# A change to a kernel

A Trainium2 kernel in raw Bass. Each change is traced through the code before it is run; then its result is given, and at the end why.

## The kernel

This version passes the check below. Parts that the changes do not touch are left out, as marked.

~~~python
from contextlib import ExitStack
import numpy as np
import concourse.bass as bass
from concourse import mybir
F32 = mybir.dt.float32
F32R = mybir.dt.float32r
F16 = mybir.dt.float16
BF16 = mybir.dt.bfloat16
I32 = mybir.dt.int32
ALU = mybir.AluOpType
ACT = mybir.ActivationFunctionType
AX_X = mybir.AxisListType.X
RMAX = bass.bass_isa.ReduceOp.max
P = 128
BEFORE_MAX = 38
EPS = 1e-5
X_SCALE = 2048.0
# ... lines 18 to 23 stand in the diff
    def link(self, engine, instruction):
        instruction.then_inc(self.sem, 1)
        self.n += 1
        engine.wait_ge(self.sem, self.base + self.n)
def some(value):
    return not isinstance(value, int) or value > 0
def build(nc, x, w_attn, b_attn, w_proj, b_proj, ln_scale, ln_bias, gate_w, Wg, Wu, Wd, sWg, sWu, sWd, rope, out):
    NTOK, C = x.shape
# ... lines 32 to 35 left out
    HD = C // H
# ... lines 37 to 40 left out
    E = Wg.shape[0]
    HID = Wg.shape[2]
    TILES = NTOK // P
    BLOCKS = (2 * NTOK + E * (P - 1)) // P
    BLOCKS += BLOCKS % 2
    CC, HC = C // P, HID // P
    WG, WU, WD = 0, 2 * CC * HID, 4 * CC * HID
    SLOT = 4 * CC * HID + 2 * HC * C
    def scratch(name, shape, dt):
        return nc.dram_tensor(name, shape, dt, kind="Internal").ap()
    x1_d = scratch("x1_d", (NTOK, C), F32)
    xhl_d = scratch("xhl_d", (NTOK + P, 2 * C), F16)
    tok_d = scratch("tok_d", (P * BLOCKS, 2), I32)
    xv = x.rearrange("(b t p) c -> b p t c", t=NT, p=P)
    x1v = x1_d.rearrange("(b j t p) c -> b j p t c", j=2, t=2, p=P)
    xhlv = xhl_d[0:NTOK].rearrange("(b j t p) c -> b j p t c", j=2, t=2, p=P)
    with ExitStack() as ctx:
        def sb(name, shape, dt):
            return ctx.enter_context(nc.sbuf_tensor(name, shape, dt))
# ... lines 60 to 73 left out
        one = sb("one", [P, 1], F32)
# ... lines 75 to 95 left out
        wal = sb_a("wal", [P, 2, 3 * C], F32R)
        wp = sb_a("wp", [P, 2, C], F32)
# ... lines 98 to 103 left out
        rope_t = early[:, 9 * C:15 * C].rearrange("p (a k n) -> p a k n", a=2, k=3)
        x_in = sb_a("x_in", [P, 2, NT, C], F32)
        xn = sb_a("xn", [P, NT, C], F32)
# ... lines 107 to 112 left out
        qkh = sb_a("qkh", [P, 4, T], F16)
        qkl = sb_a("qkl", [P, 4, T], F16)
        q_op = sb_a("q_op", [P, H // 2, T], F16)
        k_op = sb_a("k_op", [P, H, T], F16)
# ... lines 117 to 121 left out
        y = sb_a("y", [P, 2, C], F32)
        y_t = sb_a("y_t", [P, 2, 2, P], F32)
        xres = sb_a("xres", [P, NT, C], F32)
        x1 = sb_a("x1", [P, 2, 2, C], F32)
        st6b = sb_a("st6b", [P, 2, 6], F32)
        mvb = sb_a("mvb", [P, 2, 2], F32)
        rstdb = sb_a("rstdb", [P, 2], F32)
        xf = sb_a("xf", [P, 2, C], F32)
        xhl = sb_a("xhl", [P, 2, 2, 2, C], F16)
# ... lines 131 to 143 stand in the diff
        xtl = spare[:, 4 * 4 * 2 * C:4 * 4 * 2 * C + 2 * 2 * 2 * CC * P].rearrange(
            "p (a t c n) -> p a t c n", a=2, t=2, c=2 * CC)
        zero_h = sb("zero_h", [P, 2 * C], F16)
        ones_b = sb("ones_b", [P, P], BF16)
# ... lines 148 to 159 left out
        iota_b = sb("iota_b", [1, BLOCKS], F32)
        incl = sb("incl", [P, E, TILES], F32)
        zeros = sb("zeros", [P, TILES], F32)
        nblk = sb("nblk", [P, 4, E], F32)
        slot_f = sb("slot_f", [P, 2, TILES], F32)
        slot_i = sb("slot_i", [P, 2, TILES], I32)
        row_i = sb("row_i", [P, 3, 2, TILES], I32)
        dest_i = sb("dest_i", [P, TILES, 2], I32)
        tok_w = sb("tok_w", [P, TILES, 2, 2], I32)
        tok_rows = sb("tok_rows", [P, BLOCKS, 2], I32)
        no_tok = sb("no_tok", [P, BLOCKS, 2], I32)
        row_w = sb("row_w", [P, BLOCKS], F32)
# ... lines 172 to 181 stand in the diff
        ps_r = bank[6:8]
        names = ("k_zeroed const_in w_in x_in0 x_in1 res_in ops0 ops1 ops2 ops3 "
                 "pool_const attn_w qk_topped biascols scales_done "
                 "xn_done shift_done xnT_in xh_done xl_done qk_in qkh_done qkl_done v_in v_done "
                 "s_in max_done m_in m_done t_in exp_done sel_done pv_in o_done "
# ... lines 187 to 197 stand in the diff
        ops_in = [S[f"ops{g}"] for g in range(4)]
        x_loaded = [S["x_in0"], S["x_in1"]]
        x1_stored = [S["x1_out0"], S["x1_out1"]]
        xhl_stored = [S["xhl_out0"], S["xhl_out1"]]
# ... lines 202 to 224 left out
        def batches(engine, body, link=None, links=0):
            full = dict(cur=True, prev=True, prev2=True, nxt=True, nxt2=True)
# ... lines 227 to 229 left out
            before = link.n if link else 0
            with engine.Fori(0, LOOPS) as i:
                if link:
                    link.base = i * links
                body(2 * i + 3, 1, **full)
                body(2 * i + 4, 0, **full)
            if link:
                assert link.n - before == links, link.n - before
                link.base, link.n = 0, before + LOOPS * links
            body(NB - 3, 1, **full)
            body(NB - 2, 0, **{**full, "nxt2": False})
# ... lines 241 to 247 stand in the diff
        lrow_loaded = [S[f"lrow_in{k}"] for k in range(4)]
        LQ = TILES // 4
        LOGITS_END = LQ // 2
# ... lines 251 to 254 left out
        N_SH = TILES
        N_ALL = TILES + BLOCKS
        def shared_blocks(engine, body, beside=None, first=None, second=None, middle=None, link=None, links=0):
            for n in range(4):
                body(n, n % 2, n // 2, n > 0, True)
            with engine.Fori(2, LOGITS_END // 2) as i:
# ... lines 261 to 266 left out
            before = link.n if link else 0
            with engine.Fori(0, E // 2) as i:
                if link:
                    link.base = i * links
# ... lines 271 to 274 left out
            if link:
                assert link.n - before == links, link.n - before
                link.base, link.n = 0, before + E // 2 * links
# ... lines 278 to 282 left out
            with engine.Fori(0, E // 2 - 1) as i:
# ... lines 284 to 288 left out
            for k in range(4):
                n = TILES - 4 + k
                body(n, n % 2, n // 2, True, False)
                if second:
                    for m in pieces[k]:
# ... lines 294 to 305 stand in the diff
                                                   None, ALU.bitwise_and))
            link.link(dve, nc.vector.reciprocal(inv[:, r], top[:, r]))
            link.link(dve, nc.vector.tensor_scalar(wsc[:, r], inv[:, r], 2.0 ** 14, None, ALU.mult))
        def scale_columns(dve, link, r):
            power_scale(dve, link, r)
            nc.vector.tensor_scalar(silu_s[:, r:r + 1], top[:, r, 0:1], 2.0 ** -25, None, ALU.mult)
            nc.vector.tensor_scalar(h_s[:, r:r + 1], inv[:, r, 0:1], 2.0 ** -28, None, ALU.mult)
            link.link(dve, nc.vector.scalar_tensor_tensor(out=y_s[:, r:r + 1], in0=top[:, r, 0:1],
                                                          scalar=2.0 ** -11, in1=top[:, r, 1:2],
                                                          op0=ALU.mult, op1=ALU.mult))
            link.link(dve, nc.vector.tensor_tensor(y_s[:, r:r + 1], y_s[:, r:r + 1], top[:, r, 2:3], ALU.mult))
            nc.vector.tensor_copy(wsc[:, r, 3:4], wsc[:, r, 0:1]).then_inc(S["wlo_done" if r == 0 else "top_in"], 1)
        MATS = ((WG, CC * HID), (WU, CC * HID), (WD, HC * C))
        block = ctx.enter_context(nc.Block())
        @block.sync
        def _(sp):
            def load_x(b, par):
                sp.dma_start(x_in[:, par], xv[b]).then_inc(x_loaded[par], 16)
            def load_group(n, g):
                j = g // 2
                sp.wait_ge(S["qkl_done"], 4 * n + 2 * j + 2)
                sp.sem_inc(S["sp_passed"], 1)
                if some(4 * UN * n + UN * (g + 1) - 4 * UN):
                    sp.wait_ge(S["t_in"], 4 * UN * n + UN * (g + 1) - 4 * UN)
                    sp.sem_inc(S["sp_passed"], 1)
# ... lines 331 to 341 left out
            sp.dma_start(wa[0:1, 2, :], b_attn.unsqueeze(0)).then_inc(S["w_in"], 16)
            sp.dma_start(cs[:], rope.unsqueeze(0).broadcast_to([P, 2, 256])).then_inc(S["w_in"], 16)
            load_x(0, 0)
            load_x(1, 1)
            sp.dma_start(bvb[:], b_attn[2 * C:].unsqueeze(0).broadcast_to([P, C])).then_inc(S["const_in"], 16)
            sp.dma_start(bpb[:], b_proj.unsqueeze(0).broadcast_to([P, C])).then_inc(S["const_in"], 16)
# ... lines 348 to 351 left out
            sp.dma_start(gate_t[:], gate_w).then_inc(S["misc_in"], 16)
            sp.dma_start(lns[:, 0], ln_scale).then_inc(S["misc_in"], 16)
            sp.dma_start(lns[:, 1], ln_bias).then_inc(S["misc_in"], 16)
            sp.wait_ge(S["scales_done"], 1)
            for k, (src, n) in enumerate(((sWg, HID), (sWu, HID), (sWd, C))):
                sp.dma_start(shared_raw[:, k * CC * HID:(k + 1) * CC * HID].rearrange("p (c n) -> p c n", n=n),
                             src.rearrange("(c p) n -> p c n", p=P)).then_inc(S["shw_in"], 16)
            def store_half(b, j):
                sp.wait_ge(S["lo_done"], 2 * b + j + 1)
                sp.sem_inc(S["sp_passed"], 1)
# ... lines 362 to 364 left out
            def body(b, par, cur, prev, prev2, nxt, nxt2):
                if nxt2:
                    sp.wait_ge(S["xn_done"], b + 1)
                    sp.sem_inc(S["sp_passed"], 1)
                    load_x(b + 2, par)
                if prev:
                    if some(2 * (b - 1)):
                        sp.wait_ge(S["x1_done"], 2 * (b - 1))
                        sp.sem_inc(S["sp_passed"], 1)
                    sp.dma_start(xres[:], xv[b - 1]).then_inc(S["res_in"], 16)
                if cur:
                    load_group(b, 2)
                if prev2:
                    store_half(b - 2, 1)
                if cur:
                    load_group(b, 3)
                if nxt:
                    load_group(b + 1, 0)
                    load_group(b + 1, 1)
                if prev:
                    store_half(b - 1, 0)
                if not cur:
                    store_half(b - 1, 1)
# ... lines 388 to 391 left out
            def rows(n, par):
                if some(n - 1):
                    sp.wait_ge(S["xT_in"], n - 1)
                    sp.sem_inc(S["sp_passed"], 1)
                sp.dma_start(xrow[:, par], xhl_d[bass.ds(n * P, P), :]).then_inc(row_loaded[par], 16)
            def residual_rows(n, par):
                if some(n - 1):
                    sp.wait_ge(S["y_out"], n - 1)
                    sp.sem_inc(S["sp_passed"], 1)
                sp.dma_start(x1t[:, par], x1_d[bass.ds(n * P, P), :]).then_inc(x1_loaded[par], 16)
            def logit_rows(q, buf):
                if some(2 * q - 6):
                    sp.wait_ge(S["lxT_in"], 2 * q - 6)
                    sp.sem_inc(S["sp_passed"], 1)
# ... lines 406 to 414 left out
            sp.wait_ge(S["bconst"], 1)
            sp.dma_start(tok_d.rearrange("(p n) o -> p (n o)", p=P), no_tok[:].rearrange("p n o -> p (n o)")
                         ).then_inc(S["zero_st"], 16)
            sp.dma_start(xhl_d[NTOK:, :], zero_h[:]).then_inc(S["spare_st"], 16)
            sp.dma_start(out[NTOK:, :], zero_h[:].bitcast(F32)).then_inc(S["spare_st"], 16)
            def body(n, par, half, prev, with_logits):
                if not isinstance(n, int) or n < TILES - 2:
                    rows(n + 2, par)
                if not isinstance(n, int) or n < TILES - 1:
                    residual_rows(n + 1, 1 - par)
                if prev:
                    sp.wait_ge(S["y_out"], n)
                    sp.sem_inc(S["sp_passed"], 1)
                    sp.dma_start(out[bass.ds((n - 1) * P, P), :], ysb[:, 1 - par]).then_inc(y_stored[1 - par], 16)
                if with_logits:
                    logit_rows(2 * n + 4, 2 * par)
                    logit_rows(2 * n + 5, 2 * par + 1)
            def load_matrix(e, k):
                if some(48 * e + 16 * k):
                    sp.wait_ge(S["w_exp"], 48 * e + 16 * k)
                    sp.sem_inc(S["sp_passed"], 1)
# ... lines 436 to 438 left out
                sp.dma_start(dst.rearrange("p o (c n) -> p (o c) n", n=w.shape[2]), w).then_inc(S["w_exp"], 16)
# ... lines 440 to 460 left out
            for n in range(TILES - 4, TILES):
                if n == TILES - 1:
                    sp.wait_ge(scattered[0], 16 * TILES)
                    sp.wait_ge(scattered[1], 16 * TILES)
                    sp.dma_start(tok_rows[:].rearrange("p n o -> p (n o)"), tok_d.rearrange("(p n) o -> p (n o)", p=P)
                                 ).then_inc(S["rows_in"], 16)
                body(n, n % 2, 0, True, False)
            n = TILES - 1
            sp.wait_ge(S["y_out"], n + 1)
            sp.dma_start(out[n * P:(n + 1) * P, :], ysb[:, n % 2]).then_inc(y_stored[n % 2], 16)
        @block.gpsimd
        def _(pool):
# ... lines 473 to 484 left out
            nc.gpsimd.affine_select(out=mask[:], in_=mask[:], compare_op=ALU.is_ge, fill=MASKED, base=0,
                                    pattern=[[-1, P]], channel_multiplier=1).then_inc(S["pool_const"], 1)
# ... lines 487 to 490 left out
            nc.gpsimd.affine_select(out=k_sel, in_=k_sel, compare_op=ALU.not_equal, fill=-SHIFT_UNIT, base=0,
                                    pattern=[[0, NG], [-1, GH], [0, T]],
                                    channel_multiplier=1).then_inc(S["pool_const"], 1)
            pool.wait_ge(S["pool_const"], 5)
            def input_rstd(n):
                pool.wait_ge(S["var_done"], n + 1)
                pool.sem_inc(S["pool_passed"], 1)
# ... lines 498 to 502 left out
            def residual_rstd(bp, j):
                pool.wait_ge(S["varb_done"], 2 * bp + j + 1)
                pool.sem_inc(S["pool_passed"], 1)
                nc.gpsimd.tensor_tensor(rstdb[:], mvb[:, :, 1], neghalf[:, 0:2],
                                        ALU.pow).then_inc(S["rstdb_done"], 1)
            def select(G, u, half):
                pool.wait_ge(S["exp_done"], UN * G + u + 1)
                pool.sem_inc(S["pool_passed"], 1)
# ... lines 511 to 517 left out
                nc.gpsimd.affine_select(out=v, in_=v, compare_op=ALU.is_ge, fill=0.0, base=0, pattern=pat,
                                        channel_multiplier=-1).then_inc(S["sel_done"], 1)
            def body(b, par, cur, prev, prev2, nxt, nxt2):
                for g in range(NG):
                    G = 4 * b + g
                    has1 = (cur or g < 1) and (prev or g >= 1)
                    has2 = (cur or g < 2) and (prev or g >= 2)
                    for s in range(UN):
                        if s >= LAG - UN and has1:
                            select(G - 1, s + UN - LAG, (g - 1) % 2)
                        elif s < LAG - UN and has2:
                            select(G - 2, s + 2 * UN - LAG, g % 2)
                        if prev:
                            for t in range(NT):
                                if (g, s) == X_BIAS[t]:
                                    if t == 0:
                                        pool.wait_ge(S["const_in"], 48)
                                        pool.wait_ge(S["res_in"], 16 * b)
                                        pool.sem_inc(S["pool_passed"], 1)
                                    last = nc.gpsimd.tensor_tensor(xres[:, t], xres[:, t], bpb[:], ALU.add)
                                    if t == NT - 1:
                                        last.then_inc(S["xb_done"], 1)
                        if nxt2:
                            if (g, s) == RSTD:
                                input_rstd(b + 2)
                        for j, bp, there in layernorm_of(b, prev, prev2):
                            if there and (g, s) == RSTD_B[j]:
                                residual_rstd(bp, j)
                        if not cur and (g, s) == PREP_TOP:
                            pool.wait_ge(S["gprep"], 1)
                            nc.gpsimd.partition_all_reduce(top[:, 1:3, :], top[:, 1:3, :], P, RMAX
                                                           ).then_inc(S["topped"], 1)
                if not cur:
                    residual_rstd(b - 1, 1)
# ... lines 552 to 558 left out
            nc.gpsimd.iota(no_tok[:, :, 0], [[0, BLOCKS]], base=NTOK, channel_multiplier=1).then_inc(S["bconst"], 1)
            nc.gpsimd.memset(ones_b[:], 1.0)
            nc.gpsimd.memset(zeros[:], 0.0)
            nc.gpsimd.iota(iota_e[:], [[1, E]], base=0, channel_multiplier=0, allow_small_or_imprecise_dtypes=True)
            nc.gpsimd.iota(iota_j[:], [[P, TILES]], base=0, channel_multiplier=0,
                           allow_small_or_imprecise_dtypes=True)
            for k in range(2):
                nc.gpsimd.iota(tok_w[:, :, k, 0], [[P, TILES]], base=0, channel_multiplier=1)
# ... lines 567 to 572 stand in the diff
            pool.wait_ge(S["route_var"], 1)
            nc.gpsimd.tensor_tensor(rvar[:, 1], rvar[:, 0], rhalf[:], ALU.pow).then_inc(S["route_rstd"], 1)
            pool.wait_ge(S["zero_st"], 16)
            pool.wait_ge(S["slots_done"], 1)
            pool.wait_ge(S["weights_done"], 1)
            def scatter(t, par, i):
                if some(32 * i):
                    pool.wait_ge(scattered[par], 32 * i)
                    pool.sem_inc(S["pool_passed"], 1)
                nc.gpsimd.tensor_copy(to_col[:, par], dest_i[:, bass.ds(t, 1), :].rearrange("p o k -> p (o k)"))
                nc.gpsimd.tensor_copy(tw_col[:, par], tok_w[:, bass.ds(t, 1)].rearrange("p o k w -> p (o k w)")
                                      ).then_inc(S["scol"], 1)
                pool.wait_ge(S["scol"], t + 1)
                pool.sem_inc(S["pool_passed"], 1)
                for k in range(2):
                    pool.indirect_dma_start(
                        out=tok_d, out_offset=bass.IndirectOffsetOnAxis(ap=to_col[:, par, k:k + 1], axis=0),
                        in_=tw_col[:, par, 2 * k:2 * k + 2], in_offset=None).then_inc(scattered[par], 16)
            for par in range(2):
                scatter(par, par, 0)
            with pool.Fori(1, BEFORE_MAX // 2) as i:
                for par in range(2):
                    scatter(2 * i + par, par, i)
            pool.wait_ge(S["wmax_done"], 3 * E)
            nc.gpsimd.partition_all_reduce(top[:, 0, 0:3], run3[:], P, RMAX).then_inc(S["topped"], 1)
            with pool.Fori(BEFORE_MAX // 2, TILES // 2) as i:
                for par in range(2):
# ... lines 600 to 643 stand in the diff
                if t == 0:
                    act.wait_ge(S["shift_done"], n + 1)
                    if some(2 * n):
                        act.wait_ge(S["xnT_in"], 2 * n)
                last = nc.scalar.activation(xn[:, t], x_in[:, par, t], ACT.Identity, bias=shift[:, t:t + 1],
                                            scale=rstd[:, t:t + 1])
# ... lines 650 to 675 left out
            def exponentials(G, u, half):
# ... lines 677 to 679 left out
                nc.scalar.activation(prob[:, half, u, :], ps_t[u % 2][:], ACT.Exp,
                                     scale=exp_scale[:]).then_inc(S["exp_done"], 1)
# ... lines 682 to 687 left out
            def body(b, par, cur, prev, prev2, nxt, nxt2):
                for g in range(NG):
# ... lines 690 to 692 left out
                    for s in range(UN):
                        if s == M_ROWS and has1:
                            act.wait_ge(S["m_in"], G)
                            pair = 2 * ((g - 1) % 4)
                            nc.scalar.activation(
                                q_op[96:96 + GH, pair:pair + 2, :],
                                ps_m[0:GH, :].unsqueeze(1).broadcast_to([GH, 2, T]),
                                ACT.Copy, scale=1.0 / SHIFT_UNIT).then_inc(S["m_done"], 1)
# ... lines 701 to 734 left out
                        if not cur and (g, s) in PREP_HIGH:
# ... lines 736 to 738 left out
                            nc.scalar.activation(wsh[:, off:off + n], shared_raw[:, off // 2:off // 2 + n], ACT.Copy,
                                                 scale=wsc[:, 1, m:m + 1]).then_inc(S["shsplit_done"], 1)
# ... lines 741 to 748 left out
            def silu(n, par, r):
                act.wait_ge(S["g_in"], n + 1)
                if some(n - 1):
                    act.wait_ge(S["h_done"], n - 1)
                nc.scalar.activation(sg[:, par], ps_g[:], ACT.Silu, scale=silu_s[:, r:r + 1]
                                     ).then_inc(S["sg_done"], 1)
# ... lines 755 to 759 left out
            def shared(n, par, half, prev, with_logits):
                if prev:
                    high(n - 1)
                silu(n, par, 1)
# ... lines 764 to 766 left out
            def second(e, k):
                off, n = MATS[k]
                act.wait_ge(S["wlo_done"], 3 * e + 1)
                nc.scalar.activation(wbuf[:, bass.ds(e * SLOT + off, n)],
                                     wraw[:, bass.ds(e + 1, 1), off // 2:off // 2 + n],
                                     ACT.Copy, scale=wsc[:, 0, k:k + 1]).then_inc(S["whi_done"], 1)
# ... lines 773 to 776 left out
                    nc.scalar.activation(m12[:, 3], m12[:, 2], ACT.Exp).then_inc(S["exp_out"], 1)
            shared_blocks(act, shared, beside, second=second)
            high(N_SH - 1)
# ... lines 780 to 800 stand in the diff
            def stats(n, par, j):
                if j == 0:
                    dve.wait_ge(x_loaded[par], 8 * n + 16 - 8 * par)
# ... lines 804 to 809 left out
            def variance(n):
                dve.wait_ge(S["stats_taken"], n + 1)
                dve.sem_inc(S["dve_passed"], 1)
# ... lines 813 to 815 left out
                nc.vector.tensor_scalar(mv[:, :, 1], mv[:, :, 1], EPS, None,
                                        ALU.add).then_inc(S["var_done"], 1)
            def input_shift(n):
                dve.wait_ge(S["rstd_done"], n + 1)
                nc.vector.scalar_tensor_tensor(out=shift[:], in0=mv[:, :, 0], scalar=-1.0, in1=rstd[:],
                                               op0=ALU.mult, op1=ALU.mult).then_inc(S["shift_done"], 1)
# ... lines 822 to 825 left out
            def qk_low(n, i, src=ps_q):
                dve.wait_ge(S["qkh_done"], 4 * n + i + 1)
                nc.vector.scalar_tensor_tensor(out=qkl[:, i, :], in0=src[:], scalar=bcol[:, i:i + 1],
                                               in1=qkh[:, i, :], op0=ALU.add,
# ... lines 830 to 917 left out
            def divide(bp, q):
# ... lines 919 to 924 left out
                nc.vector.tensor_tensor(y[:, q % 2].rearrange("p (h d) -> p h d", d=HD), ov[:, :, 0:HD],
                                        rec[:, q % 2].unsqueeze(2).broadcast_to([P, H, HD]),
                                        ALU.mult).then_inc(S["y_done"], 1)
# ... lines 928 to 941 left out
            def residual_variance(bp, j):
                dve.wait_ge(S["x1_taken"], 2 * bp + j + 1)
                dve.sem_inc(S["dve_passed"], 1)
# ... lines 945 to 948 left out
                nc.vector.tensor_scalar(mvb[:, :, 1], mvb[:, :, 1], EPS, None,
                                        ALU.add).then_inc(S["varb_done"], 1)
# ... lines 951 to 965 left out
            def prepare_maxima():
                dve.wait_ge(S["shw_in"], 48)
                dve.wait_ge(S["misc_in"], 48)
# ... lines 969 to 992 left out
            def prepare_low(m):
                off, n = MATS[m]
                dve.wait_ge(S["shsplit_done"], m + 1)
                nc.vector.scalar_tensor_tensor(out=wsh[:, off + n:off + 2 * n],
                                               in0=shared_raw[:, off // 2:off // 2 + n],
                                               scalar=wsc[:, 1, m:m + 1], in1=wsh[:, off:off + n],
                                               op0=ALU.mult, op1=ALU.subtract).then_inc(S["gprep"], 1)
# ... lines 1000 to 1057 left out
            def step(instruction):
                link.link(dve, instruction)
# ... lines 1060 to 1078 left out
            def choose():
                V.tensor_tensor(sel[:], oh[:, 0], oh[:, 1], ALU.add).then_inc(S["sel_ready"], 1)
                step(V.tensor_tensor(tmp[:], lg[:], per_tile(m12[:, 0]), ALU.subtract))
                V.tensor_tensor(m12[:, 2], m12[:, 1], m12[:, 0], ALU.subtract).then_inc(S["exp_in"], 1)
            def weigh():
# ... lines 1084 to 1090 left out
                V.tensor_tensor(tok_w[:, :, 0, 1].bitcast(F32), rw[:, 1], rw[:, 0], ALU.mult)
                V.tensor_tensor(tok_w[:, :, 1, 1].bitcast(F32), rw[:, 2], rw[:, 0], ALU.mult
                                ).then_inc(S["weights_done"], 1)
            def count():
                dve.wait_ge(S["ranks_in"], 1)
                totals = ps_r[1][:].rearrange("p (t e) -> p e t", e=E)
                for e in range(E):
                    last = V.tensor_tensor_scan(out=incl[:, e], data0=totals[:, e], data1=zeros[:], initial=0.0,
                                                op0=ALU.add, op1=ALU.add)
                step(last)
            def count_blocks():
                cmp = lg2[:].rearrange("p t e -> p (t e)").rearrange("p (e t) -> p e t", e=E)
                step(V.tensor_tensor(cmp, incl[:, :, TILES - 1:TILES].broadcast_to([P, E, TILES]),
                                     iota_j[:].unsqueeze(1).broadcast_to([P, E, TILES]), ALU.is_gt))
                step(V.tensor_reduce(nblk[:, 0], cmp, AX_X, ALU.add))
                step(V.tensor_tensor_scan(out=nblk[:, 1], data0=nblk[:, 0], data1=zeros[:, 0:E], initial=0.0,
                                          op0=ALU.add, op1=ALU.add))
                step(V.tensor_tensor(nblk[:, 2], nblk[:, 1], nblk[:, 0], ALU.subtract))
                step(V.tensor_scalar(nblk[:, 3], nblk[:, 2], float(P), None, ALU.mult))
            def rows_in_order():
                step(V.tensor_tensor(lg[:], inclt, ps_r[1][:].rearrange("p (t e) -> p t e", e=E), ALU.subtract))
                step(V.tensor_tensor(lg[:], lg[:], ranks, ALU.add))
                step(V.tensor_tensor(lg[:], lg[:], per_expert(nblk[:, 3]), ALU.add))
            def place():
                for k in range(2):
                    step(V.tensor_tensor(lg2[:], oh[:, k], lg[:], ALU.mult))
                    step(V.tensor_reduce(slot_f[:, k], lg2[:], AX_X, ALU.add))
                step(V.tensor_copy(slot_i[:], slot_f[:]))
                V.tensor_scalar(row_i[:, 0], slot_i[:], P - 1, None, ALU.bitwise_and)
                step(V.tensor_scalar(row_i[:, 1], slot_i[:], 7, None, ALU.logical_shift_right))
                V.scalar_tensor_tensor(out=dest_i[:].rearrange("p t k -> p k t"), in0=row_i[:, 0],
                                       scalar=float(BLOCKS), in1=row_i[:, 1],
                                       op0=ALU.mult, op1=ALU.add).then_inc(S["slots_done"], 1)
            def experts_of_blocks():
                step(V.tensor_tensor(blk_cmp[:], iota_b[:].unsqueeze(2).broadcast_to([1, BLOCKS, E - 1]),
# ... lines 1126 to 1132 stand in the diff
            dve.wait_ge(S["bconst"], 2)
            step(V.tensor_scalar(rvar[:, 0], var_all[:], EPS, None, ALU.add))
            step(V.reciprocal(rvar[:, 1], rvar[:, 0]))
            step(V.tensor_tensor(rvar[:, 0], rvar[:, 1], var_all[:], ALU.mult))
            V.tensor_scalar(rvar[:, 0], rvar[:, 0], EPS, None, ALU.add).then_inc(S["route_var"], 1)
# ... lines 1138 to 1143 left out
            def take_rows(n, par):
                dve.wait_ge(S["xT_in"], n + 1)
                if some(n - 1):
                    dve.wait_ge(S["u_in"], n - 1)
                nc.vector.tensor_copy(xt[:, par].rearrange("p c n -> p (c n)"), ps_x16[:, 0:2 * C]
                                      ).then_inc(S["xt_done"], 1)
# ... lines 1150 to 1154 left out
            def hidden(n, par, r):
                dve.wait_ge(S["u_in"], n + 1)
                dve.wait_ge(S["sg_done"], n + 1)
                if some(n):
                    dve.wait_ge(S["hT_in"], n)
                nc.vector.scalar_tensor_tensor(out=hb[:], in0=ps_u[:], scalar=h_s[:, r:r + 1], in1=sg[:, par],
                                               op0=ALU.mult, op1=ALU.mult).then_inc(S["h_done"], 1)
            def result(n, par, half):
                dve.wait_ge(S["yp_in"], n + 1)
                if some(16 * half):
                    dve.wait_ge(y_stored[par], 16 * half)
                dve.wait_ge(x1_loaded[par], 16 * half + 16)
                nc.vector.scalar_tensor_tensor(out=ysb[:, par], in0=ps_z[:, 0:C], scalar=y_s[:, 1:2],
                                               in1=x1t[:, par], op0=ALU.mult, op1=ALU.add
                                               ).then_inc(S["y_out"], 1)
            def shared(n, par, half, prev, with_logits):
# ... lines 1171 to 1177 left out
                if not isinstance(n, int) or n < TILES - 1:
                    take_rows(n + 1, 1 - par)
                if prev:
                    result(n - 1, 1 - par, half - 1 if par == 0 else half)
            def first(e, k):
                dve.wait_ge(S["w_exp"], 48 * e + 48)
                off, n = MATS[k]
                link.link(dve, nc.vector.tensor_reduce(
                    top[:, 0, k:k + 1], wraw[:, bass.ds(e + 1, 1), off // 2:off // 2 + n].rearrange(
                        "p o n -> p (o n)"), AX_X, ALU.max, apply_absolute_value=True))
                link.link(dve, nc.vector.tensor_tensor(run3[:, k:k + 1], run3[:, k:k + 1], top[:, 0, k:k + 1],
                                                       ALU.max))
                nc.vector.sem_inc(S["wmax_done"], 1)
            def second(e, k):
                off, n = MATS[k]
                dve.wait_ge(S["whi_done"], 3 * e + k + 1)
                nc.vector.scalar_tensor_tensor(
                    out=wbuf[:, bass.ds(e * SLOT + (off + n), n)],
                    in0=wraw[:, bass.ds(e + 1, 1), off // 2:off // 2 + n].rearrange("p o n -> p (o n)"),
                    scalar=wsc[:, 0, k:k + 1], in1=wbuf[:, bass.ds(e * SLOT + off, n)],
                    op0=ALU.mult, op1=ALU.subtract).then_inc(S["wlo_done"], 1)
            take_rows(0, 0)
# ... lines 1200 to 1202 left out
            AFTER = {8: route_logits, 9: lambda: largest(0, lg), 10: lambda: one_hot(0),
                     11: lambda: largest(1, lg2), 12: lambda: one_hot(1), 13: choose, 15: weigh, 16: count,
# ... lines 1205 to 1208 left out
            shared_blocks(dve, shared, beside, first, second, middle, link, 12)
            low(N_SH - 1)
            result(N_SH - 1, (N_SH - 1) % 2, (N_SH - 1) // 2)
# ... lines 1212 to 1223 stand in the diff
        @block.tensor
        def _(pe):
            def transpose_xn(n, c, out=None):
# ... lines 1227 to 1390 left out
            def body(b, par, cur, prev, prev2, nxt, nxt2):
                for g in range(NG):
                    G = 4 * b + g
                    has1 = (cur or g < 1) and (prev or g >= 1)
                    has2 = (cur or g < 2) and (prev or g >= 2)
                    for s in range(UN):
                        if cur:
                            scores(b, G, g, s)
                        if s == MAXIMA and has1:
                            maxima(b, G, g)
                        if s >= LAG - UN and has1:
                            shifted(G - 1, (g - 1) % 4, s + UN - LAG)
                        elif s < LAG - UN and has2:
                            shifted(G - 2, (g - 2) % 4, s + 2 * UN - LAG)
                        if has2 and s in MIX:
                            mix(G - 2, (g - 2) % 4, par if g >= 2 else 1 - par, b if g >= 2 else b - 1,
                                MIX.index(s))
                        if nxt:
                            for c in range(2):
                                if (g, s) == XN_T[c]:
                                    transpose_xn(b + 1, c)
                            for i in range(4):
                                if (g, s) == QK[i]:
                                    project_qk(b + 1, i)
                            for j in range(2):
                                if (g, s) == V_PROJ[j]:
                                    project_v(b + 1, j)
                        if prev:
                            for q in range(NT):
                                if (g, s) == O_T[q]:
                                    transpose_o(b - 1, 1 - par, q)
                            for j in range(2):
                                if (g, s) == Y_T[j]:
                                    transpose_y(b - 1, j)
                                if (g, s) == PROJ[j]:
                                    project_out(b, b - 1, j, not cur)
                        if not cur and (g, s) == PREP_SUM:
                            pe.wait_ge(S["top_in"], 2)
                            for k in range(2):
                                for c in range(CC):
                                    last = nc.tensor.matmul(bank[0][:, E * k:E * (k + 1)], ones_f[:],
                                                            gs_t[:, CC * k + c], start=(c == 0), stop=(c == CC - 1))
                            last.then_inc(S["gsum"], 1)
# ... lines 1434 to 1449 left out
            def logits(n, p):
                h = p % 2
                pe.wait_ge(S[f"lxt_done{h}"], 2 * n + (p // 2 + 1))
                for t in range(2):
                    last = products(ps_l[:, bass.ds((8 * n + (2 * p + t)) * E, E)],
                                    [((xtl[:, h, t, c, :], xtl[:, h, t, CC + c, :]),
                                      (gate_hl[:, 0, c, :], gate_hl[:, 1, c, :])) for c in range(CC)])
                last.then_inc(S["lg_in"], 1)
            def weights(w, off, k, n, size):
# ... lines 1459 to 1470 stand in the diff
                return xt[:, par, c, :], xt[:, par, CC + c, :]
            def gate(n, par, w):
                pe.wait_ge(S["xt_done"], n + 1)
# ... lines 1474 to 1489 left out
            def down(n, w):
                pe.wait_ge(S["hl_done"], n + 1)
                if some(n):
                    pe.wait_ge(S["y_out"], n)
                products(ps_z[:, 0:C], [((hth[:, k, :], htl[:, k, :]), weights(w, WD, k, C, HC * C))
                                        for k in range(HC)]).then_inc(S["yp_in"], 1)
            def shared(n, par, half, prev, with_logits):
# ... lines 1497 to 1510 left out
                if not isinstance(n, int) or n < TILES - 1:
                    transpose_rows(n + 1, 1 - par, row_loaded, half + par)
# ... lines 1513 to 1529 left out
            transpose_hidden(N_SH - 1)
            down(N_SH - 1, None)
            pe.wait_ge(S["wlo_done"], 3 * E + 1)
            pe.wait_ge(S["blk_done"], 1)
            offset = [pe.alloc_register("offset_even"), pe.alloc_register("offset_odd")]
# ... lines 1535 to 1541 stand in the diff
                gate(n, par, begin)
                up(n, par, begin)
                if prev:
# ... lines 1545 to 1551 stand in the diff
            transpose_rows(N_SH, 0, row_gathered, 0)
            routed_blocks(pe, routed)
            transpose_hidden(N_ALL - 1)
            down(N_ALL - 1, at(offset[(N_ALL - 1) % 2]))
def rope_table(heads, hd):
# ... lines 1557 to 1559 left out
    return np.concatenate([k * np.float32(hd ** -0.5), k], axis=1)
# ... lines 1561 to 1578 left out
    out = nc.dram_tensor("out_x", (rows + P, shape[-1]), F32, kind="ExternalOutput").ap()
# ... lines 1580 to 1582 left out
~~~

## The check

Each version is built for the chip and then run in the instruction-level simulator with its race detector on. The run must end, and the outputs must be finite and agree with the reference within bounds. A version can fail by a data race, a semaphore race, a deadlock, NaN or inf, wrong values, a read of memory that it has not written, or a refusal by the build. The simulator fills memory that was never written with NaN and refuses most reads of bytes that still belong to an earlier tile.

## Change 1, to the kernel above

~~~diff
--- before.py
+++ after.py
@@ -18,6 +18,7 @@
 SHIFT_UNIT = 32768.0
 MASKED = -1e30
 DVE_LINKS = 18
+ROWS_AHEAD = 4
 class Count:
     def __init__(self, sem):
         self.sem, self.base, self.n = sem, 0, 0
@@ -131,13 +132,13 @@
         ctx_a.close()
         wbuf = sb("wbuf", [P, (E + 1) * SLOT], F16)
         wraw = wbuf[:].bitcast(F32).rearrange("p (s n) -> p s n", s=E + 1)
-        xrow = sb("xrow", [P, 2, 2 * C], F16)
+        xrow = sb("xrow", [P, ROWS_AHEAD, 2 * C], F16)
         xt = sb("xt", [P, 2, 2 * CC, P], F16)
         sg = sb("sg", [P, 2, HID], F32)
         hb = sb("hb", [P, HID], F32)
         hth = sb("hth", [P, HC, P], F16)
         htl = sb("htl", [P, HC, P], F16)
-        ysb = sb("ysb", [P, 2, C], F32)
+        ysb = sb("ysb", [P, ROWS_AHEAD, C], F32)
         x1t = sb("x1t", [P, 2, C], F32)
         spare = wbuf[:, (E - 1) * SLOT:]
         lrow = spare[:, 0:4 * 4 * 2 * C].rearrange("p (a t n) -> p a t n", a=4, t=4)
@@ -172,10 +173,12 @@
         blk_cmp = sb("blk_cmp", [1, BLOCKS, E - 1], F32)
         blk_f = sb("blk_f", [1, BLOCKS], F32)
         blk_off = sb("blk_off", [1, BLOCKS], I32)
+        blk_new = sb("blk_new", [1, BLOCKS, E - 1], F32)
+        blk_first = sb("blk_first", [1, BLOCKS], F32)
+        blk_turn = sb("blk_turn", [1, BLOCKS], F32)
+        blk_wait = sb("blk_wait", [1, BLOCKS], I32)
         to_col = sb("to_col", [P, 2, 2], I32)
         tw_col = sb("tw_col", [P, 2, 4], I32)
-        ga_col = sb("ga_col", [P, 2, 1], I32)
-        ad_col = sb("ad_col", [P, 2, 1], I32)
         ps_g, ps_u, ps_h, ps_x, ps_z, ps_l = bank[0], bank[1], bank[2], bank[3], bank[4], bank[5]
         ps_x16 = ps_x[:].bitcast(F16)
         ps_lx = [bank[k][:].bitcast(F16) for k in (6, 7)]
@@ -187,11 +190,11 @@
                  "ot_in y_done yT_in yT_done pr_in x1_done xb_done "
                  "var_done rstd_done varb_done rstdb_done xf_done hi_done lo_done "
                  "x1_out0 x1_out1 xhl_out0 xhl_out1 dve_link pool_link "
-                 "shw_in shsplit_done misc_in bconst row_in0 row_in1 rowg0 rowg1 x1t_in0 x1t_in1 w_exp "
+                 "shw_in shsplit_done misc_in bconst row_in0 row_in1 rowg0 rowg1 rowg2 rowg3 x1t_in0 x1t_in1 w_exp "
                  "xT_in xt_done g_in sg_done u_in h_done hT_in hh_done hl_done yp_in y_out "
                  "y_st0 y_st1 lg_in top_in topped wmax_done whi_done wlo_done gprep gsum "
                  "stats_taken x1_taken scol route_var route_rstd exp_in exp_out sel_ready ranks_in slots_done "
-                 "zero_st scat0 scat1 rows_in blk_done gcol acol y_added spare_st "
+                 "zero_st scat0 scat1 rows_in blk_done added0 added1 added2 added3 spare_st "
                  "lrow_in0 lrow_in1 lrow_in2 lrow_in3 lxT_in lxt_done0 lxt_done1 row_w_done "
                  "weights_done pool_passed sp_passed dve_passed").split()
         S = {n: sem(n) for n in names}
@@ -241,7 +244,8 @@
             body(NB - 1, 1, **{**full, "nxt2": False, "nxt": False})
             body(NB, 0, cur=False, prev=True, prev2=True, nxt=False, nxt2=False)
         row_loaded = [S["row_in0"], S["row_in1"]]
-        row_gathered = [S["rowg0"], S["rowg1"]]
+        row_gathered = [S[f"rowg{k}"] for k in range(ROWS_AHEAD)]
+        y_added = [S[f"added{k}"] for k in range(ROWS_AHEAD)]
         y_stored = [S["y_st0"], S["y_st1"]]
         x1_loaded = [S["x1t_in0"], S["x1t_in1"]]
         scattered = [S["scat0"], S["scat1"]]
@@ -294,12 +298,12 @@
                         second(E - 2 + m // 3, m % 3)
         def routed_blocks(engine, body):
             for k in range(4):
-                body(N_SH + k, k % 2, (N_SH + k) // 2, k > 0, True)
-            with engine.Fori(0, BLOCKS // 2 - 3) as i:
-                for k in range(2):
-                    body(2 * i + (N_SH + 4 + k), k, i + (N_SH // 2 + 2), True, True)
-            for k in range(2):
-                body(N_ALL - 2 + k, k, N_ALL // 2 - 1, True, k == 0)
+                body(N_SH + k, k, 0, k > 0, True)
+            with engine.Fori(1, BLOCKS // 4 - 1) as i:
+                for k in range(4):
+                    body(4 * i + (N_SH + k), k, i, True, True)
+            for k in range(4):
+                body(N_ALL - 4 + k, k, BLOCKS // 4 - 1, True, k < 3)
         def power_scale(dve, link, r):
             link.link(dve, nc.vector.tensor_scalar(top[:, r], top[:, r], 1e-9, None, ALU.max))
             link.link(dve, nc.vector.tensor_scalar(top[:, r].bitcast(I32), top[:, r].bitcast(I32), 0x7F800000,
@@ -567,6 +571,8 @@
             link.link(pool, nc.gpsimd.memset(before_b[:], 1.0))
             link.link(pool, nc.gpsimd.affine_select(out=before_b[:], in_=before_b[:], compare_op=ALU.is_gt,
                                                     fill=0.0, base=0, pattern=[[1, P]], channel_multiplier=-1))
+            nc.gpsimd.iota(blk_turn[:], [[16, BLOCKS // ROWS_AHEAD], [0, ROWS_AHEAD]], base=0, channel_multiplier=0,
+                           allow_small_or_imprecise_dtypes=True)
             nc.gpsimd.iota(iota_b[:], [[1, BLOCKS]], base=0, channel_multiplier=0,
                            allow_small_or_imprecise_dtypes=True).then_inc(S["bconst"], 1)
             pool.wait_ge(S["bconst"], 2)
@@ -600,44 +606,41 @@
                     scatter(2 * i + par, par, i)
             pool.wait_ge(S["rows_in"], 16)
             pool.wait_ge(S["spare_st"], 32)
-            def gather(n, par):
-                pool.wait_ge(S["xT_in"], n - 1)
-                pool.sem_inc(S["pool_passed"], 1)
-                nc.gpsimd.tensor_copy(ga_col[:, par, :], tok_rows[:, bass.ds(n - N_SH, 1), 0]
-                                      ).then_inc(S["gcol"], 1)
-                pool.wait_ge(S["gcol"], n - (N_SH - 1))
+            pool.wait_ge(S["blk_done"], 1)
+            def gather(k):
+                used = N_SH + k - ROWS_AHEAD + 1
+                pool.wait_ge(S["xT_in"], max(used, N_SH))
                 pool.sem_inc(S["pool_passed"], 1)
                 pool.indirect_dma_start(
-                    out=xrow[:, par], out_offset=None, in_=xhl_d,
-                    in_offset=bass.IndirectOffsetOnAxis(ap=ga_col[:, par, :], axis=0),
-                ).then_inc(row_gathered[par], 16)
-            def add(n, par):
-                nc.gpsimd.tensor_copy(ad_col[:, par, :], tok_rows[:, bass.ds(n - N_SH, 1), 0]
-                                      ).then_inc(S["acol"], 1)
-                pool.wait_ge(S["acol"], n - (N_SH - 1))
-                pool.sem_inc(S["pool_passed"], 1)
-                if some(n - N_SH):
-                    pool.wait_ge(S["y_added"], 16 * (n - N_SH))
+                    out=xrow[:, k % ROWS_AHEAD], out_offset=None, in_=xhl_d,
+                    in_offset=bass.IndirectOffsetOnAxis(ap=tok_rows[:, k, 0:1], axis=0),
+                ).then_inc(row_gathered[k % ROWS_AHEAD], 16)
+            def add(k):
+                if k > 1:
+                    pool.wait_ge(y_added[(k - 2) % ROWS_AHEAD], 16 * ((k - 2) // ROWS_AHEAD) + 16)
                     pool.sem_inc(S["pool_passed"], 1)
-                pool.wait_ge(S["y_out"], n + 1)
+                if k > 0:
+                    before = 16
+                    if k > ROWS_AHEAD:
+                        before = pool.value_load(blk_wait[0:1, k - 1:k], min_val=16, max_val=16 * BLOCKS)
+                    pool.wait_ge(y_added[(k - 1) % ROWS_AHEAD], before)
+                    pool.sem_inc(S["pool_passed"], 1)
+                pool.wait_ge(S["y_out"], N_SH + k + 1)
                 pool.sem_inc(S["pool_passed"], 1)
                 pool.indirect_dma_start(
-                    out=out, out_offset=bass.IndirectOffsetOnAxis(ap=ad_col[:, par, :], axis=0),
-                    in_=ysb[:, par], in_offset=None, compute_op=ALU.add).then_inc(S["y_added"], 16)
-            for n in range(N_SH, N_SH + 4):
-                gather(n, n % 2)
+                    out=out, out_offset=bass.IndirectOffsetOnAxis(ap=tok_rows[:, k, 0:1], axis=0),
+                    in_=ysb[:, k % ROWS_AHEAD], in_offset=None, compute_op=ALU.add
+                ).then_inc(y_added[k % ROWS_AHEAD], 16)
+            for k in range(ROWS_AHEAD - 1):
+                gather(k)
             for par in range(2):
                 pool.wait_ge(y_stored[par], 16 * (TILES // 2))
-            for n in range(N_SH, N_SH + 2):
-                gather(n + 4, n % 2)
-                add(n, n % 2)
-            with pool.Fori(0, BLOCKS // 2 - 3) as i:
-                for par in range(2):
-                    gather(2 * i + (N_SH + 6 + par), par)
-                    add(2 * i + (N_SH + 2 + par), par)
-            for n in range(N_ALL - 4, N_ALL):
-                add(n, n % 2)
-            pool.wait_ge(S["y_added"], 16 * BLOCKS)
+            for k in range(BLOCKS):
+                if k + ROWS_AHEAD - 1 < BLOCKS:
+                    gather(k + ROWS_AHEAD - 1)
+                add(k)
+            for k in range(ROWS_AHEAD):
+                pool.wait_ge(y_added[k], 16 * (BLOCKS // ROWS_AHEAD))
         @block.scalar
         def _(act):
             def normalise(n, par, t):
@@ -780,21 +783,21 @@
             act.wait_ge(S["row_w_done"], 1)
             for par in range(2):
                 act.wait_ge(y_stored[par], 16 * (TILES // 2))
-            def result(n, par):
+            def result(n, slot, turn):
                 act.wait_ge(S["yp_in"], n + 1)
-                if some(n - N_SH - 1):
-                    act.wait_ge(S["y_added"], 16 * (n - (N_SH + 1)))
-                nc.scalar.activation(ysb[:, par], ps_z[:, 0:C], ACT.Copy, scale=row_w[:, bass.ds(n - N_SH, 1)]
+                if some(turn):
+                    act.wait_ge(y_added[slot], 16 * turn)
+                nc.scalar.activation(ysb[:, slot], ps_z[:, 0:C], ACT.Copy, scale=row_w[:, bass.ds(n - N_SH, 1)]
                                      ).then_inc(S["y_out"], 1)
-            def routed(n, par, half, prev, nxt):
+            def routed(n, slot, turn, prev, nxt):
                 if prev:
                     high(n - 1)
-                silu(n, par, 0)
+                silu(n, slot % 2, 0)
                 if prev:
-                    result(n - 1, 1 - par)
+                    result(n - 1, (slot - 1) % ROWS_AHEAD, turn if slot else turn - 1)
             routed_blocks(act, routed)
             high(N_ALL - 1)
-            result(N_ALL - 1, (N_ALL - 1) % 2)
+            result(N_ALL - 1, (BLOCKS - 1) % ROWS_AHEAD, BLOCKS // ROWS_AHEAD - 1)
         @block.vector
         def _(dve):
             link = Count(S["dve_link"])
@@ -1126,7 +1129,16 @@
                                      nblk[0:1, 1, 0:E - 1].unsqueeze(1).broadcast_to([1, BLOCKS, E - 1]),
                                      ALU.is_ge))
                 step(V.tensor_reduce(blk_f[:], blk_cmp[:], AX_X, ALU.add))
-                V.tensor_scalar(blk_off[:], blk_f[:], float(SLOT), None, ALU.mult).then_inc(S["blk_done"], 1)
+                step(V.tensor_scalar(blk_off[:], blk_f[:], float(SLOT), None, ALU.mult))
+                step(V.tensor_scalar(blk_f[:], iota_b[:], 1.0, None, ALU.add))
+                step(V.tensor_tensor(blk_new[:], blk_f[:].unsqueeze(2).broadcast_to([1, BLOCKS, E - 1]),
+                                     nblk[0:1, 1, 0:E - 1].unsqueeze(1).broadcast_to([1, BLOCKS, E - 1]),
+                                     ALU.is_equal))
+                step(V.tensor_scalar(blk_f[:], blk_f[:], nblk[0:1, 1, E - 1:E], None, ALU.is_ge))
+                step(V.tensor_reduce(blk_first[:], blk_new[:], AX_X, ALU.max))
+                step(V.tensor_tensor(blk_f[:], blk_f[:], blk_first[:], ALU.max))
+                V.scalar_tensor_tensor(out=blk_wait[:], in0=blk_f[:], scalar=16.0, in1=blk_turn[:],
+                                       op0=ALU.mult, op1=ALU.add).then_inc(S["blk_done"], 1)
             dve.wait_ge(S["lo_done"], 2 * NB)
             for stored in (*x1_stored, *xhl_stored):
                 dve.wait_ge(stored, 16 * NB)
@@ -1212,12 +1224,12 @@
             dve.wait_ge(S["rows_in"], 16)
             nc.vector.tensor_scalar(row_w[:], tok_rows[:, :, 1].bitcast(F32), y_s[:, 0:1], None, ALU.mult
                                     ).then_inc(S["row_w_done"], 1)
-            def routed(n, par, half, prev, nxt):
+            def routed(n, slot, turn, prev, nxt):
                 if prev:
                     low(n - 1)
-                hidden(n, par, 0)
+                hidden(n, slot % 2, 0)
                 if nxt:
-                    take_rows(n + 1, 1 - par)
+                    take_rows(n + 1, 1 - slot % 2)
             take_rows(N_SH, 0)
             routed_blocks(dve, routed)
             low(N_ALL - 1)
@@ -1459,12 +1471,12 @@
                 if w is None:
                     return wsh[:, off + k * n:off + (k + 1) * n], wsh[:, off + size + k * n:off + size + (k + 1) * n]
                 return (wbuf[:, bass.ds(w + (off + k * n), n)], wbuf[:, bass.ds(w + (off + size + k * n), n)])
-            def transpose_rows(n, par, arrived, count):
-                pe.wait_ge(arrived[par], 16 * count + 16)
+            def transpose_rows(n, slot, arrived, count):
+                pe.wait_ge(arrived[slot], 16 * count + 16)
                 if some(n):
                     pe.wait_ge(S["xt_done"], n)
                 for c in range(2 * CC):
-                    last = nc.tensor.transpose(ps_x16[:, P * c:P * (c + 1)], xrow[:, par, P * c:P * (c + 1)],
+                    last = nc.tensor.transpose(ps_x16[:, P * c:P * (c + 1)], xrow[:, slot, P * c:P * (c + 1)],
                                                ident_h[:])
                 last.then_inc(S["xT_in"], 1)
             def x_pair(par, c):
@@ -1535,7 +1547,8 @@
             offset_down = pe.alloc_register("offset_down")
             def at(register):
                 return pe.snap(register, min_val=0, max_val=(E - 1) * SLOT)
-            def routed(n, par, half, prev, nxt):
+            def routed(n, slot, turn, prev, nxt):
+                par = slot % 2
                 if prev:
                     transpose_hidden(n - 1)
                 begin = at(offset[par])
@@ -1545,7 +1558,8 @@
                     pe.reg_mov(offset_down, offset[1 - par])
                 if nxt:
                     pe.reg_load(offset[1 - par], blk_off[0:1, bass.ds(n - (N_SH - 1), 1)])
-                    transpose_rows(n + 1, 1 - par, row_gathered, half + (par - N_SH // 2))
+                    transpose_rows(n + 1, (slot + 1) % ROWS_AHEAD, row_gathered,
+                                   turn if slot < ROWS_AHEAD - 1 else turn + 1)
                 if prev:
                     down(n - 1, at(offset_down))
             pe.reg_load(offset[0], blk_off[0:1, 0:1])
~~~

### Trace

1. Hunks in order.
- `ROWS_AHEAD = 4` is a new constant.
- `xrow` and `ysb` go from 2 to 4 slots in SBUF.
- `blk_new`, `blk_first`, `blk_turn` and `blk_wait` are added; `ga_col` and `ad_col` go.
- Semaphores: `rowg2`, `rowg3` and `added0..3` come; `gcol`, `acol` and `y_added` go. The lists `row_gathered` and `y_added` have four entries.
- `routed_blocks` runs four bodies per trip and passes `slot` and `turn`.
- Pool gets an iota into `blk_turn`. Its gather and add loops become static, with a wait value loaded from `blk_wait`.
- ACT `result` waits per slot.
- DVE `experts_of_blocks` gets six more links and a new final instruction. DVE `routed` uses `slot % 2`.
- PE `transpose_rows` takes a slot out of four.

2. Is BLOCKS divisible by 4? It is `(2*NTOK + E*(P-1))//P`, made even. With E below 128 the quotient is 2·TILES + E − 1, and an even E gives 2·TILES + E. `TILES // 4` and `E // 2` are used as whole parts. For TILES = 64 and E = 8 (an example, since the shapes are not printed) it is 135, then 136, and 136/4 = 34. E = 4 gives 132 and E = 16 gives 144. An E of 2 or 6 would leave a remainder, and the printed lines do not fix E. For the usual powers of two from 4 up it divides.

3. Block coverage with B = 136. The first four bodies are blocks 0..3 with turn 0. `Fori(1, 33)` gives 4i+k, so 4..131, and the tail gives 132..135 with turn 33. Only block 135 has `nxt` false, and only block 0 has `prev` false. N_SH is a multiple of 4 where TILES is, so `slot % 2` equals the old parity; `xt` and `sg` stay consistent across PE, DVE and ACT.

4. `xrow` slots. Gather k writes slot k%4 after `xT_in >= max(N_SH+k-3, N_SH)`. The former reader of that slot is block k-4, whose transpose raises `xT_in` to N_SH+k-3. Gathers 0..2 wait for N_SH, so every shared transpose has finished with slots 0 and 1. Gather 3 waits for N_SH as well. Gather 4 waits for N_SH+1, block 0 read. This closes.

5. Arrival counts on PE. The opening `transpose_rows(N_SH, 0, row_gathered, 0)` waits rowg0 >= 16. In the body at slot 0, turn 0 the next is slot 1, count 0, value 16. At slot 3, turn 0 it is slot 0, count 1, value 32, which gather 4 completes. Middle: block 67 is slot 3, turn 16, and block 68 waits rowg0 >= 16·17+16 = 288, the 18th gather on that slot (0, 4, …, 68). Last: block 135 waits rowg3 >= 16·33+16 = 544, 34 gathers. Two gathers on one semaphore are not in flight together, since gather k waits for a transpose that itself waited for gather k-4's full 16.

6. `ysb` slots. ACT writes block m's slot after `y_added[slot] >= 16*turn`. Block 4: turn 1, waits added0 >= 16, which is add 0. The body at slot 0 in trip i=1 handles block 3 with turn i-1 = 0; `some` lets the expression through, and the wait is for 0, met at once, correct since slot 3 was never used. Slots 0 and 1 had shared results read by SP's stores, and ACT waits for both `y_stored` first. The final result is block 135: slot 3, turn 33, waits 528, that is add 131. Closed.

7. Can the engines block each other? Pool issues gather k+3 before add k. Gather k+3 needs block k-1 transposed. Add k needs `y_out >= N_SH+k+1`, whose `down(k)` sits in PE's body k+1 behind the transpose of k+2, and gather k+2 is already issued. ACT's result k needs add k-4 only. The chain always moves. At the tail no gather is issued past 135, and PE's last body has no `nxt`. The new Pool wait on `blk_done` concerns DVE work that PE also awaits before the routed blocks; its exact place among the `AFTER` tasks is left out.

8. Ordering of accumulating DMAs into `out`. The Trainium skill's DMA page says an accumulate reads and later writes its destination with nothing holding the bytes, so overlapping adds must wait for full completion. Add k always waits for add k-2: `16*((k-2)//4)+16` on its slot. Add k-1 is the question. For k = 1..4 `before` is 16, the full first count of slots 0..3. For k > 4 it is `blk_wait[k-1]`.

9. What does `blk_wait[j]` hold? `blk_turn[j]` is 16·(j//4) by the pattern `[[16, BLOCKS//4],[0,4]]`. `blk_f` becomes j+1; `blk_new` is 1 where j+1 equals a cumulative block end of experts 0..E-2; the second `blk_f` is 1 where j+1 reaches the total in `nblk[…, E-1]`. The final value is 16·(j//4)+16 if block j+1 begins another expert or lies past the end, else 16·(j//4). The first form is exactly add j's completion. For j = 4 the smallest value is 16, matching `min_val=16`.

10. Are unguarded neighbours disjoint? Blocks j and j+1 of one expert hold different rows of that expert, and a token occurs once per expert, as the two one-hot choices go to different experts. Padding goes to row NTOK+p, and only an expert's last block and the blocks past the end have padding; the successor of each either starts a new expert or is past the end, so it waits. An empty expert only repeats a cumulative end. Does the checker accept two indirect writes in flight to distinct rows? `scatter` already issues two DMAs per tile into `tok_d` with nothing between them, and another tile's on the other parity, in the version that passes, so row-level separation is accepted there.

11. Semaphore values of `y_added`. Add k and add k-4 share one, but add k waits for k-2, which waited for k-4. The weaker `blk_wait` value 16·(j//4) is met only by add j-4 and earlier, all complete. Final waits are 16·34 per slot, 34 adds each. Closed.

12. Who writes the new bytes? `blk_turn` by Pool's iota before the `iota_b` iota that raises `bconst`; both use partition 0, so the same Q7 core in order, and DVE waits `bconst >= 2`. `blk_wait` is written by DVE with `blk_done`, and Pool waits on it before `value_load`. `tok_rows` is covered by `rows_in`. In the DVE chain every step has a link wait, so same-engine reads after writes are closed. `nblk[0:1, 1, E-1:E]` is an fp32 [1,1] scalar pointer on one partition, legal. The int32 output lies in SBUF.

13. Link bookkeeping: the assertion of 12 covers the `E // 2` loop only, with two `first` links times six. A task run once cannot sit in it, so six more links elsewhere only move `link.n`.

14. Space. `xrow` +2·2C·2 bytes, `ysb` +2·C·4, `blk_new` BLOCKS·(E-1)·4 and `blk_first`, `blk_turn` and `blk_wait` BLOCKS·4 each: about 9 KiB for C = 256, E = 8. The total cannot be formed. These buffers follow `ctx_a.close()`, so later ones shift over attention memory. DVE waits `lo_done` and all stores; Pool's guard before its constants is in left-out lines 552–558. The repeated `value_load` uses registers whose allocation no printed line shows.

15. Weighing: no printed line gives a fault. The riskiest new access is add k overlapping add k-1 on `out`; `pool.wait_ge(y_added[(k - 1) % ROWS_AHEAD], before)` with `blk_wait` closes it. What remains is shifted aliasing, space and register use, all unseen. A pass is forecast.

Verdict before the run: it passes the check (chance of passing: 77 in 100).

### Result

The version passed the check. It also gave the right result on a Trainium2 chip.

## Why change 1 passed

A near version failed with a data race:

~~~text
RaceCondition: Single-core race (core 0)
READ(out_x) without proper synchronization with prior op WRITE(out_x) that updates added2 to 528, but this READ only waited on added2 >= 512. Both are SDMA packets (numbered per (queue, engine) ring, over the whole run, in the order their producers registered them): prior is packet #392 on SWDGE queue 0 (qPoolDynamic) engine 8; current is packet #394 on SWDGE queue 0 (qPoolDynamic) engine 8: same ring (engine 8), but no packet from #392 up to (not including) #394 carries DMB, and a bit on the later packet itself orders nothing before it. Remedy: DMB on the earlier packet (or one between them)  [cut]
[cut]
~~~

From that version to this one:

~~~diff
--- before.py
+++ after.py
@@ -175,4 +175,5 @@
         blk_off = sb("blk_off", [1, BLOCKS], I32)
         blk_new = sb("blk_new", [1, BLOCKS, E - 1], F32)
+        blk_first = sb("blk_first", [1, BLOCKS], F32)
         blk_turn = sb("blk_turn", [1, BLOCKS], F32)
         blk_wait = sb("blk_wait", [1, BLOCKS], I32)
@@ -1134,5 +1135,7 @@
                                      nblk[0:1, 1, 0:E - 1].unsqueeze(1).broadcast_to([1, BLOCKS, E - 1]),
                                      ALU.is_equal))
-                step(V.tensor_reduce(blk_f[:], blk_new[:], AX_X, ALU.max))
+                step(V.tensor_scalar(blk_f[:], blk_f[:], nblk[0:1, 1, E - 1:E], None, ALU.is_ge))
+                step(V.tensor_reduce(blk_first[:], blk_new[:], AX_X, ALU.max))
+                step(V.tensor_tensor(blk_f[:], blk_f[:], blk_first[:], ALU.max))
                 V.scalar_tensor_tensor(out=blk_wait[:], in0=blk_f[:], scalar=16.0, in1=blk_turn[:],
                                        op0=ALU.mult, op1=ALU.add).then_inc(S["blk_done"], 1)
~~~

The easiest place to break is the accumulating DMA of add k into `out` while add k-1 is in flight. The DMA page of the Trainium skill decides it: an accumulate reads its destination and writes it later, so a second one on the same bytes must wait for the first one's semaphore.

For k > 4 the wait on add k-1 takes its value from `blk_wait[k-1]`. It needs the full count whenever both blocks can name the same row. Within one expert the rows differ. At an expert's end, and past the last used block, they may not: unused entries all carry `NTOK` plus the partition.

The near version set the mark only from `blk_new`, which covers the ends of experts 0 to E-2. Its message shows a READ of `out_x` that waited for added2 >= 512 while the prior WRITE raises it to 528. By the code, 528 = 16·33 is slot 2's 33rd add, block 130, and the reader is likely add 131. 512 = 16·(130//4) is the unmarked value.

The line `nblk[0:1, 1, E - 1:E], None, ALU.is_ge` marks every j with j+1 at or past the total, and `ALU.max` joins it to `blk_first`. With 131 at or past the total, entry 130 then holds 528. Adds k-2 and older are held by the fixed wait.

The trace in hindsight. Steps 8 to 10 decided it: they derived both forms of `blk_wait` and gave the reason for the past-the-end mark, which the near version lacks. 

The pass settles the doubts of steps 2 and 14 for the tested shapes: BLOCKS divides by 4, space suffices, the repeated `value_load` builds, and the shifted buffers race with nothing. It also bears out step 10's reading that unguarded adds to distinct rows are accepted. Steps 2 and 14 used example values of TILES, E and C, since the input shapes are not printed. Step 13 assumed that a task run once lies outside the counted loop, also unseen.

To carry over. When a wait between consecutive accumulating indirect DMAs is relaxed by data, check every pair that can name one row, including padding blocks after the last group as well as the borders between groups.
